# A change to a kernel

A Trainium2 kernel in raw Bass. Each change is traced through the code before it is run; then its result is given, and at the end why.

## The inputs

From the reference program:

~~~python
kernel_name = 'mk_xattn_ffn_d1_seqx_r4_fd9c96'
~~~

The reference program's inputs, by name, type and shape:

~~~text
x: float32 [4, 512, 512]
ctx_2048: float32 [4, 512, 512]
mask_BxSx4224_bf0: bool [4, 512, 1056]
L0_xattn_wq: float32 [512, 512]
L0_xattn_wk: float32 [512, 512]
L0_xattn_wv: float32 [512, 512]
L0_xattn_wo: float32 [512, 512]
L0_ffn_gate_w: float32 [64, 512]
L0_ffn_gate_up_proj: float32 [64, 512, 384]
L0_ffn_down_proj: float32 [64, 192, 512]
L0_ffn_shared_gate_w: float32 [384, 512]
L0_ffn_shared_up_w: float32 [384, 512]
L0_ffn_shared_down_w: float32 [512, 384]
~~~

## The kernel

This version passes the check below. Parts that the changes do not touch are left out, as marked.

~~~python
from contextlib import ExitStack
import numpy as np
import concourse.bass as bass
from concourse import mybir
F32 = mybir.dt.float32
F32R = mybir.dt.float32r
BF16 = mybir.dt.bfloat16
I32 = mybir.dt.int32
U32 = mybir.dt.uint32
ALU = mybir.AluOpType
ACT = mybir.ActivationFunctionType
AX = mybir.AxisListType
P = 128
B, S, D = 4, 512, 512
T = B * S
C = D // P
NT = S // P
KV = 2 * S
E, K, CAP = 64, 6, 128
I = 192
SI = 2 * I
EPS = 1e-5
SCALE = float(D) ** -0.5
ROWS = T + CAP
OVER = float(1 << 20)
BANKS = 4
FIRST = [("xnT", i) for i in range(NT)] + [("q", m) for m in range(C)] + [("k", m) for m in range(C)] + [("v", 0)]
def groups_of(more):
    nxt = more * 1
    return (
        [("pT", n) for n in range(6)] + [("v", 1), ("pT", 6), ("pT", 7), ("v", 2), ("v", 3)]
        + [("av", 0), ("av", 1)] + [("xnT", 0), ("xnT", 1)] * nxt + [("av", 2), ("av", 3)]
        + [("xnT", 2), ("xnT", 3)] * nxt + [("wo", i) for i in range(NT)]
        + [("q", 0), ("q", 1)] * nxt + [("x2T", i) for i in range(NT)] + [("q", 2), ("q", 3)] * nxt
        + ([("logitsT", 0), ("k", 0), ("logits", 0), ("k", 1), ("k", 2), ("k", 3), ("v", 0), ("pos", 0), ("pos", 1)]
           if more else [("logits", 0), ("logits", 1), ("pos", 0), ("tab", 0), ("tabw", 0)])
    )
GROUPS = {"first": FIRST, True: groups_of(True), False: groups_of(False)}
PER = len(GROUPS[True])
assert PER % BANKS == 0
AT = {key: {name: n for n, name in enumerate(groups)} for key, groups in GROUPS.items()}
SPLIT = {key: [g for g in groups if g[0] in ("xnT", "q", "k", "v", "pT", "av", "x2T")]
         for key, groups in GROUPS.items()}
SPLIT_AT = {key: {name: n for n, name in enumerate(groups)} for key, groups in SPLIT.items()}
FIRST_ITEMS = ["gate", "wq'", "wk'", "ctxT'", "wv'"]
ITEMS = ["ctx", "wo", "ctxT'", "wq'", "wk'", "wv'"]
LAST_ITEMS = ["ctx", "wo", "sg", "su", "sd"]
WSLOT = {"wq'": 0, "wk'": 1, "wv'": 0, "wo": 1}
def place(b, key, group):
    return AT[key][group] if key == "first" else len(FIRST) + b * PER + AT[key][group]
def split_place(b, key, group):
    if key == "first":
        return SPLIT_AT[key][group]
    return len(SPLIT["first"]) + b * len(SPLIT[True]) + SPLIT_AT[key][group]
def item_index(key, name):
    if key == "first":
        return FIRST_ITEMS.index(name)
    return len(FIRST_ITEMS) + (ITEMS if key else LAST_ITEMS).index(name)
def item_place(b, key, name):
    return item_index(key, name) + (0 if key == "first" else b * len(ITEMS))
def wait_alone(eng, sem, value, passed):
    eng.wait_ge(sem, value)
    eng.sem_inc(passed, 1)
def attention_and_router(nc, ctx, sem, t, table, x2_rows, second_sum, x2T_kept, kept):
    def sb(name, shape, dt=F32):
        return ctx.enter_context(nc.sbuf_tensor(name, shape, dt))
    def pair(name, shape):
        return sb(name + "_hi", shape, F32R), sb(name + "_lo", shape, F32R)
    ident, slot, rows, own = kept.ident, kept.slot, kept.rows, kept.own
    stage = sb("stage", [P, 2, C * D])
    w = pair("w", [P, 2, C * D])
    gate = sb("gate", [P, C, 2, E], F32R)
# ... lines 73 to 91 left out
    before = sb("before", [P, P], BF16)
    ones = sb("ones", [P, P], BF16)
    iota_e = sb("iota_e", [P, E])
    half = sb("half", [P, NT])
# ... lines 96 to 116 left out
    earlier = sb("earlier", [P, NT + 1, E], BF16)
# ... lines 118 to 121 left out
    def plain(h):
        return h.bitcast(F32)
    def three(operand):
        return tuple(h[:, 0:3, :] for h in operand)
    kept.sg, kept.su = [tuple(h[:, 0:3, :].rearrange("p c n -> p (c n)") for h in k) for k in (kT, ctxT)]
    kept.sd = three(xnT)
    kept.shidT = tuple(h[:, C:C + 3, :] for h in pT)
    kept.x2T = {0: v, 1: v, 2: x2T, 3: x2T}
# ... lines 130 to 134 left out
    bank = ctx.enter_context(nc.psum_tensor("bank", [P, BANKS, 512], F32))
    scores = ctx.enter_context(nc.psum_tensor("scores", [P, 2, KV], F32))
# ... lines 137 to 174 left out
    kept.idx_ready = sem("idx_ready")
    kept.routed = sem("routed")
    kept.x2T_loaded = [sem("x2T_loaded0"), sem("x2T_loaded1")]
    kept.x2_stored, kept.base_stored, kept.pads_stored = x2_stored, base_stored, pads_stored
    kept.item_low, kept.shared_split = item_low, item_place(B - 1, False, "sd") + 1 + 2
    kept.attended = place(B - 1, False, ("av", C - 1)) + 1
    kept.rows_ready, kept.slots_free = rows_ready, slots_free
    kept.sum_cleared = sem("sum_cleared")
    kept.group_full, kept.projected = group_full, place(B - 1, False, ("wo", NT - 1)) + 1
# ... lines 184 to 189 left out
    def flat(operand):
        return tuple(h[:, :, :].rearrange("p c n -> p (c n)") for h in operand)
    def weight(name):
        return tuple(h[:, WSLOT[name], :].rearrange("p (c n) -> p c n", n=D) for h in w)
    def item_dest(name):
        if name in WSLOT:
            return tuple(h[:, WSLOT[name], :] for h in w)
        if name == "gate":
            return gate[:, :, 0, :], gate[:, :, 1, :]
        if name in ("sg", "su"):
            return kept.sg if name == "sg" else kept.su
        if name == "sd":
            return tuple(h.rearrange("p c n -> p (c n)") for h in kept.sd)
        return flat({"ctxT'": ctxT, "ctx": cx}[name])
    def item_stage(key, name):
        to = stage[:, item_index(key, name) % 2, :]
        if name == "gate":
            return to[:, 0:C * E].rearrange("p (c e) -> p c e", e=E)
        return to[:, 0:3 * D] if name in ("sg", "su", "sd") else to
    def split_dest(group):
        kind, n = group
        if kind in ("xnT", "x2T"):
            return tuple(h[:, :, n * P:(n + 1) * P] for h in (xnT if kind == "xnT" else x2T))
        if kind == "pT":
            i, c = n // 2, (n % 2) * 4
            return tuple(h[:, c:c + 4, i * P:(i + 1) * P] for h in pT)
        to = {"q": qT, "k": kT, "v": v, "av": qT}[kind]
        return tuple(h[:, n:n + 1, :] for h in to)
    def bank_of(key, group):
        return bank[:, (AT[key][group] + (0 if key == "first" else len(FIRST))) % BANKS, :]
    def split_source(key, group):
        inner = P if group[0] in ("xnT", "x2T", "pT") else 512
        return bank_of(key, group).rearrange("p (c n) -> p c n", n=inner)
# ... lines 223 to 283 left out
    def gpsimd(pool):
        steps = [0]
        def link(ins):
            steps[0] += 1
            ins.then_inc(pool_step, 1)
            pool.wait_ge(pool_step, steps[0])
# ... lines 290 to 313 left out
        def first_norm(n):
            pool.wait_ge(var_ready, n + 1)
            pool.tensor_tensor(rstd[:, :], veps[:, :], half[:, :], ALU.pow).then_inc(rstd_ready, 1)
        def body(b, more):
            for i in range(NT):
# ... lines 319 to 345 left out
    def scalar(act, two):
        def high_item(b, key, name):
            n = item_index(key, name)
            loads = n // 2 + 1 if key == "first" else b * (len(ITEMS) // 2) + n // 2 + 1
            act.wait_ge(stage_loaded[n % 2], loads * 16)
            act.activation(item_dest(name)[0], item_stage(key, name), ACT.Copy).then_inc(item_high, 1)
        def after(b, key, group):
            act.wait_ge(group_full, place(b, key, group) + 1)
        def high(b, key, group):
            after(b, key, group)
            act.activation(split_dest(group)[0], split_source(key, group), ACT.Copy).then_inc(high_done, 1)
        def exp(b, i):
            act.wait_ge(negmax_ready, b * NT + i + 1)
            act.activation(pbuf[:, i % 2, :], scores[:, i % 2, :], ACT.Exp,
                           bias=negmax[:, i:i + 1], scale=SCALE,
                           accum_out=rowsum[:, i:i + 1]).then_inc(exp_done, 1)
        def body(b, more):
            def h(*groups):
                for group in groups:
                    high(b, more, group)
# ... lines 366 to 385 left out
            else:
                high_item(b, more, "sd")
                act.wait_ge(group_full, kept.projected)
                two.act_weights(act, 0, 2)
                two.act_silu(act, 0)
            if more:
                h(("q", 0), ("q", 1))
            h(*[("x2T", i) for i in range(NT)])
            if not more:
                two.act_high(act, 0)
                two.act_silu(act, 1)
            if more:
                high_item(b, more, "wk'")
                h(("q", 2), ("q", 3))
                high_item(b, more, "wv'")
                h(("k", 0))
            act.wait_ge(negtop_ready, b + 1)
# ... lines 403 to 410 left out
                    h(("k", 1))
            if not more:
                act.wait_ge(hot_ready, 1)
                for i in range(NT):
                    act.activation(hot_tok[:, i * K:(i + 1) * K, :], hot[:, i * K:(i + 1) * K, :], ACT.Copy,
                                   scale=value[:, i:i + 1]).then_inc(hot_tok_ready, 1)
                two.act_silu(act, 2)
                two.act_high(act, 1)
                two.act_high(act, 2)
                act.wait_ge(hot_w_made, 1)
                for n in range(2):
                    act.activation(hot_w[n][:, :, 0, :], hot[:, n * 2 * K:(n + 1) * 2 * K, :],
                                   ACT.Copy).then_inc(hot_w_high, 1)
            if more:
                h(("k", 2), ("k", 3))
            if more:
                h(("v", 0))
                act.wait_ge(x2_stored, (b + 1) * 16 * NT)
                exp(b + 1, 0)
                exp(b + 1, 1)
        for name in ("gate", "wq'"):
            high_item(0, "first", name)
        for i in range(NT):
# ... lines 434 to 448 left out
    def vector(dve, two):
        LINKS = 38
# ... lines 451 to 453 left out
        def link(ins, alone=False):
            step[0] += 1
            ins.then_inc(vec_step, 1)
            if batch[0] is None:
                first[0] = step[0]
                dve.wait_ge(vec_step, step[0])
            elif alone:
                wait_alone(dve, vec_step, batch[0] * LINKS + first[0] + step[0], passed)
            else:
                dve.wait_ge(vec_step, batch[0] * LINKS + first[0] + step[0])
        def low_item(b, key, name):
            dve.wait_ge(item_high, item_place(b, key, name) + 1)
            hi, lo = item_dest(name)
            dve.tensor_tensor(lo, item_stage(key, name), hi.bitcast(F32),
                              ALU.subtract).then_inc(item_low, 1)
        def low(b, key, group):
            dve.wait_ge(high_done, split_place(b, key, group) + 1)
            hi, lo = split_dest(group)
            dve.tensor_tensor(lo, split_source(key, group), hi.bitcast(F32),
                              ALU.subtract).then_inc(group_taken, 1)
        def layernorm_stats(by_tile=False):
            for i in range(NT):
                if by_tile:
                    dve.wait_ge(x_tile_loaded[i], 16)
                last = dve.bn_stats(stats[:, i, :], xn[:, i, :])
            link(last, alone=True)
            for i in range(NT):
                last = dve.bn_aggr(mv[:, i, :], stats[:, i, :])
            link(last)
            dve.tensor_scalar(veps[:, :], mv[:, :, 1], EPS, None, ALU.add).then_inc(var_ready, 1)
        def layernorm_apply():
            for i in range(NT):
                dve.tensor_scalar(xn[:, i, :], xn[:, i, :], mv[:, i, 0:1], rstd[:, i:i + 1],
                                  ALU.subtract, ALU.mult).then_inc(xn_ready, 1)
        def maximum(b, i):
            dve.wait_ge(scores_full, b * NT + i + 1)
            link(dve.reduce_max(mx[:, i:i + 1], scores[:, i % 2, :], AX.X))
            dve.tensor_scalar(negmax[:, i:i + 1], mx[:, i:i + 1], -SCALE, None,
                              ALU.mult).then_inc(negmax_ready, 1)
        def last_routes(b, after):
            products = kept.products
            tmp = products[0][:, 0:3 * E].rearrange("p (a e) -> p a e", e=E)
            two.dve_hid(dve, 0)
            two.dve_weights(dve, 0, 1)
            two.dve_low(dve, 0)
            two.dve_weights(dve, 1, 2)
            low_logits = products[3][:, 0:2 * E].rearrange("p (i e) -> p i e", e=E)
            for n in range(2):
                tiles = (2 * n, 2 * n + 1)
                after(("logits", n))
                sides = bank_of(False, ("logits", n))[:, 0:4 * E].rearrange("p (i h e) -> p i h e", h=2, e=E)
                link(dve.tensor_copy(low_logits, sides[:, :, 1, :]))
# ... lines 506 to 509 left out
            link(last)
            dve.tensor_scalar(negtop[:, :], top8[:, :, 0], -1.0, None, ALU.mult).then_inc(negtop_ready, 1)
            for i in range(NT):
                last = dve.max_index(arg8[:, i, :], top8[:, i, :], logits[:, i, :])
# ... lines 514 to 521 left out
            third = [products[k][:, 0:NT * E].rearrange("p (i e) -> p i e", e=E) for k in range(3)]
            for k in range(3):
                last = dve.tensor_tensor(third[k], hot_of[:, :, 2 * k, :], hot_of[:, :, 2 * k + 1, :], ALU.add)
            link(last)
            link(dve.tensor_tensor(chosen[:, :, :], third[0], third[1], ALU.add))
            dve.tensor_tensor(chosen_b[:, :, :], chosen[:, :, :], third[2], ALU.add).then_inc(chosen_ready, 1)
            two.dve_hid(dve, 1)
            after(("pos", 0))
            pos = bank_of(False, ("pos", 0))[:, 0:NT * E].rearrange("p (i e) -> p i e", e=E)
            for i in range(NT):
                last = dve.tensor_tensor(products[i][:, 0:K * E].rearrange("p (k e) -> p k e", e=E), hot_of[:, i, :, :],
                                         pos[:, i, :].unsqueeze(1).to_broadcast([P, K, E]), ALU.mult)
            link(last)
            dve.nop().then_inc(group_taken, 1)
# ... lines 536 to 538 left out
            link(last)
            for i in range(NT):
                dve.tensor_tensor(at_slot[i // 2][:, (i % 2) * K:(i % 2 + 1) * K, :],
                                  iota_s.unsqueeze(1).to_broadcast([P, K, CAP]),
                                  posk[:, i, :].unsqueeze(2).to_broadcast([P, K, CAP]),
                                  ALU.is_equal).then_inc(slots_hot, 1)
            two.dve_low(dve, 1)
            dve.wait_ge(kept.tab_loaded, 16)
            after(("tab", 0))
            added = bank_of(False, ("tab", 0))[:, 0:E]
            dve.scalar_tensor_tensor(out=tmp[:, 0, :], in0=added, scalar=0.0,
                                     in1=own[:, 0:1].to_broadcast([P, E]), op0=ALU.not_equal, op1=ALU.mult)
            link(dve.tensor_tensor(tmp[:, 1, :], added, kept.tab[:, :, 0], ALU.add))
            link(dve.tensor_tensor(kept.idx_all[:, 0:E], tmp[:, 1, :], tmp[:, 0, :], ALU.subtract))
            dve.nop().then_inc(group_taken, 1)
            dve.nop().then_inc(kept.idx_ready, 1)
            two.dve_hid(dve, 2)
            two.dve_low(dve, 2)
            dve.wait_ge(router_exp, (b + 1) * 2 * NT)
            link(dve.reciprocal(einv[:, :], esum[:, :]))
            link(dve.tensor_tensor(weight_k[:, :, :], e8[:, :, 0:K], einv[:, :].unsqueeze(2).to_broadcast([P, NT, K]),
                                   ALU.mult))
            dve.wait_ge(hot_tok_ready, NT)
            link(dve.tensor_tensor(hot, hot, weight_k[:, :, :].rearrange("p i k -> p (i k)").unsqueeze(2)
                                   .to_broadcast([P, NT * K, E]), ALU.mult))
            dve.nop().then_inc(hot_w_made, 1)
            for n in range(2):
# ... lines 566 to 575 left out
        def body(b, more):
            step[0] = 0
            batch[0] = b
            def after(group):
                dve.wait_ge(group_full, place(b, more, group) + 1)
            def l(*groups):
                for group in groups:
                    low(b, more, group)
            def second_norm(i):
                dve.wait_ge(rstd_ready, b * (NT + 1) + 1 + (1 if more else 0) + i + 1)
                dve.tensor_scalar(x2[:, i, :], res[:, i, :], mv2[:, i, 0:1], rstd2[:, i:i + 1],
                                  ALU.subtract, ALU.mult).then_inc(x2_ready, 1)
            maximum(b, 2)
            l(*[("pT", n) for n in range(4)])
# ... lines 590 to 656 left out
            link(last)
            dve.tensor_scalar(negtop[:, :], top8[:, :, 0], -1.0, None, ALU.mult).then_inc(negtop_ready, 1)
            for i in range(NT):
                last = dve.max_index(arg8[:, i, :], top8[:, i, :], logits[:, i, :])
# ... lines 661 to 732 left out
    def tensor(pe, two):
        def cols(n, width=P):
            return slice(n * width, (n + 1) * width)
        ALL = slice(None)
        def project(b, key, *groups):
            for group in groups:
                kind, m = group
                wt = weight("w" + kind + "'")
                claim(b, key, group)
                if kind == "v":
                    terms = [(at(xnT, ALL, c, cols(m)), at(wt, ALL, c, ALL)) for c in range(C)]
                else:
                    terms = [(at(wt, ALL, c, cols(m)), at(xnT, ALL, c, ALL)) for c in range(C)]
                chain(key, group, terms)
        def at(operand, *index):
            return tuple(h[index] for h in operand)
        def claim(b, key, group):
            pe.wait_ge(group_taken, place(b, key, group) + 1)
        def taken(b, key, group):
            pe.wait_ge(group_taken, place(b, key, group) + 1 + BANKS)
        def item(b, key, name):
            pe.wait_ge(item_low, item_place(b, key, name) + 1 + 2)
        def chain(key, group, terms):
            for n, (still, moving) in enumerate(terms):
                last = product(pe, bank_of(key, group), still, moving, n == 0, n == len(terms) - 1)
            last.then_inc(group_full, 1)
        def transposes(b, key, group, source):
            claim(b, key, group)
            for j in range(4):
                last = pe.transpose(bank_of(key, group)[:, cols(j)], source[:, cols(j)], ident[:, :])
            last.then_inc(group_full, 1)
        def scores_of(b, i):
            if i >= 2:
                pe.wait_ge(exp_done, b * NT + i - 1)
            for half_, keys in ((0, ctxT), (1, kT)):
                for c in range(C):
                    last = product(pe, scores[:, i % 2, cols(half_, S)], at(qT, ALL, c, cols(i)),
                                   at(keys, ALL, c, ALL), c == 0, c == C - 1)
            last.then_inc(scores_full, 1)
        def last_routes(b):
            two.pe_gate(pe, 1)
            for n in range(2):
                claim(b, False, ("logits", n))
                for i in (2 * n, 2 * n + 1):
                    taken(b, False, ("x2T", i))
                    for c in range(C):
                        sides = gate[:, c, :, :].rearrange("p h e -> p (h e)")
                        out = bank_of(False, ("logits", n))[:, cols(i % 2, 2 * E)]
                        pe.matmul(out, x2T[0][:, c, cols(i)], sides, start=c == 0, stop=False)
                        last = pe.matmul(out, x2T[1][:, c, cols(i)], sides, start=False, stop=c == C - 1)
                last.then_inc(group_full, 1)
            two.pe_up(pe, 1)
            pe.wait_ge(chosen_ready, b + 1)
            claim(b, False, ("pos", 0))
            for i in range(NT):
                pos = bank_of(False, ("pos", 0))[:, cols(i, E)]
                pe.matmul(pos, ones[:, :], earlier[:, 0, :], start=True, stop=False)
                for o in range(i):
                    pe.matmul(pos, ones[:, :], chosen_b[:, o, :], start=False, stop=False)
                last = pe.matmul(pos, before[:, :], chosen_b[:, i, :], start=False, stop=True)
            last.then_inc(group_full, 1)
            two.pe_gate(pe, 2)
            two.pe_up(pe, 2)
            claim(b, False, ("tab", 0))
            pe.wait_ge(hot_tok_ready, NT)
            for i in range(NT):
                pe.wait_ge(slots_hot, i + 1)
                for k in range(K):
                    a = i * K + k
                    last = pe.matmul(bank_of(False, ("tab", 0))[:, 0:E], at_slot[i // 2][:, a % (2 * K), :],
                                     hot_tok[:, a, :], start=a == 0, stop=a == NT * K - 1)
            last.then_inc(group_full, 1)
            two.pe_gate(pe, 3)
            two.pe_up(pe, 3)
            two.pe_prologue(pe)
            claim(b, False, ("tabw", 0))
            for a in range(NT * K):
                n = a // (2 * K)
                if a % (2 * K) == 0:
                    pe.wait_ge(hot_w_ready, n + 1)
                last = pe.matmul(bank_of(False, ("tabw", 0))[:, 0:2 * E], at_slot[n][:, a % (2 * K), :],
                                 hot_w[n][:, a % (2 * K), :, :].rearrange("p h e -> p (h e)"),
                                 start=a == 0, stop=a == NT * K - 1)
            last.then_inc(group_full, 1)
        def body(b, more):
            def pT_of(i):
                pe.wait_ge(exp_done, b * NT + i + 1)
                for n in (2 * i, 2 * i + 1):
                    transposes(b, more, ("pT", n), pbuf[:, i % 2, cols(n % 2, 512)])
            def next_xnT(*tiles):
                for i in tiles:
                    pe.wait_ge(xn_ready, (b + 1) * NT + i + 1)
                    transposes(b, more, ("xnT", i), xn[:, i, :])
# ... lines 826 to 858 left out
                taken(b, more, ("xnT", NT - 1))
                item(b, more, "wq'")
                project(b, more, ("q", 0), ("q", 1))
            if not more:
                item(b, more, "sd")
                two.pe_gate(pe, 0)
                two.pe_up(pe, 0)
            for i in range(NT):
                pe.wait_ge(x2_ready, b * NT + i + 1)
                transposes(b, more, ("x2T", i), x2[:, i, :])
            if not more:
                last_routes(b)
                return
# ... lines 872 to 918 left out
    return Programs(sync, gpsimd, scalar, vector, tensor)
def product(pe, out, still, moving, first, last):
    pe.matmul(out, still[0], moving[0], start=first, stop=False)
    pe.matmul(out, still[0], moving[1], start=False, stop=False)
    return pe.matmul(out, still[1], moving[0], start=False, stop=last)
GU = C * 2 * I
HP = 2 * P
RING = 3
EO = 4
PAIRS = [(b, m) for b in (0, B - 1, *range(1, B - 1)) for m in range(3)]
LEAD_PAIRS = 4
LEAD_TILES = 2
TILES_OF = {b: [(b, i) for i in range(NT)] for b in range(B)}
def shared_events():
    events = []
    for b in (0, B - 1, *range(1, B - 1)):
        for n, pair in enumerate(PAIRS):
            if pair[0] == b and n >= LEAD_PAIRS:
                events += [("gate", n), ("up", n)]
        events += [("down", tile) for tile in TILES_OF[b]]
    return [e for e in events if e[0] != "down" or e[1] not in TILES_OF[0][:LEAD_TILES]]
EVENT_AT, BEGUN_AT = {}, {}
# ... lines 941 to 945 left out
EVENT_STEP = {event: step for step, event in EVENT_AT.items()}
SETS = [("shared", tile) for tile in TILES_OF[0][:LEAD_TILES]]
# ... lines 948 to 951 left out
SET_NO = {what: r for r, what in enumerate(SETS)}
assert len(SETS) == E + T // P and len(SETS) % 2 == 0
PIECES = [("gu", 0, 0), ("gu", 0, 1), ("gu", 1, 0), ("gu", 1, 1), ("dn", 0, 0), ("gu", 2, 0), ("gu", 2, 1),
          ("dn", 1, 0), ("gu", 3, 0), ("gu", 3, 1), ("dn", 2, 0)]
LEAD = len(PIECES)
# ... lines 957 to 959 left out
PIECE_NO = {piece: n for n, piece in enumerate(PIECES)}
def experts(nc, ctx, sem, t, table, x2_rows, second_sum, x2T_kept, kept):
    def sb(name, shape, dt=F32):
        return ctx.enter_context(nc.sbuf_tensor(name, shape, dt))
    KB = 256
    gu_raw = sb("gu_raw", [P, RING, GU])
    dn_raw = [sb(f"dn_raw{n}", [P, 2 * D]) for n in range(2)]
    gu = [(sb(f"gu_hi{n}", [P, GU], F32R), sb(f"gu_lo{n}", [P, GU], F32R)) for n in range(2)]
# ... lines 968 to 976 left out
    silu = sb("silu", [P, 2, KB])
# ... lines 978 to 980 left out
    kept.products = products
    xg = sb("xg", [P, 3, D])
    hid = sb("hid", [P, 2, HP])
# ... lines 984 to 986 left out
    xgT = sb("xgT_hi", [P, 2, D], F32R), sb("xgT_lo", [P, 2, D], F32R)
    dn_raw.append(sb("dn_raw2", [P, 2 * D]))
    ident, tab, idx_all = kept.ident, kept.tab, kept.idx_all
    ps_hidT = ctx.enter_context(nc.psum_tensor("ps_hidT", [P, 512], F32))
    ps_xgT = ctx.enter_context(nc.psum_tensor("ps_xgT", [P, 512], F32))
    ps_dn = ctx.enter_context(nc.psum_tensor("ps_dn", [P, 2, 512], F32))
    ps_gu = ctx.enter_context(nc.psum_tensor("ps_gu", [P, 2, 512], F32))
    ps_sh = ctx.enter_context(nc.psum_tensor("ps_sh", [P, 2, 512], F32))
    gu_loaded = [[sem(f"gu_loaded{n}_{part}") for part in range(2)] for n in range(RING)]
    dn_loaded = [sem(f"dn_loaded{n}") for n in range(RING)]
    gathered = [sem(f"gathered{n}") for n in range(3)]
    weights_high = sem("weights_high")
    weights_split = sem("weights_split")
    xgT_full = sem("xgT_full")
    xgT_high = sem("xgT_high")
    xgT_low = sem("xgT_low")
    gu_full = sem("gu_full")
    silu_ready = sem("silu_ready")
    hid_made = sem("hid_made")
# ... lines 1006 to 1008 left out
    sgate_full = sem("sgate_full")
    sup_full = sem("sup_full")
    ssilu_ready = sem("ssilu_ready")
    shid_made = sem("shid_made")
# ... lines 1013 to 1017 left out
    summed = sem("summed")
    def half(part):
        return slice(part * GU // 2, (part + 1) * GU // 2)
    def cols(n, width=P):
        return slice(n * width, (n + 1) * width)
    def pair_banks(n):
        return ps_gu if n in (0, 2) else ps_sh
    def banks_before(n):
        return max(0, n - 2) if n < LEAD_PAIRS else n - 1
    def load_gu(sp, n):
        for part in range(2):
            if n >= RING:
                sp.wait_ge(weights_split, PIECE_NO["gu", n - RING, part] + 1)
            sp.dma_start(gu_raw[:, n % RING, half(part)], t["gate_up"][n][:, half(part)]
                         ).then_inc(gu_loaded[n % RING][part], 16)
    def load_dn(sp, n):
        to = dn_raw[n % RING]
        if n >= RING:
            sp.wait_ge(weights_split, PIECE_NO["dn", n - RING, 0] + 1)
        sp.dma_start(to[:, 0:D], t["down"][n][0:P, :]).then_inc(dn_loaded[n % RING], 16)
        sp.dma_start(to[0:I - P, D:2 * D], t["down"][n][P:I, :]).then_inc(dn_loaded[n % RING], 16)
    def load_x2T(sp, b):
        for h in range(2):
            to = kept.x2T[b][h].rearrange("p c n -> p (c n)") if b >= 2 else \
                kept.x2T[b][h][:, :, :].rearrange("p c n -> p (c n)")
            sp.dma_start(to.bitcast(F32), x2T_kept[b, h]).then_inc(kept.x2T_loaded[b // 2], 16)
    def before_last_rows(sp):
        sp.wait_ge(kept.slots_free, B)
        sp.dma_start(tab[:, :, :].rearrange("p e b -> p (e b)"),
                     table.rearrange("(s e) b -> s (e b)", s=CAP)).then_inc(kept.tab_loaded, 16)
        sp.wait_ge(kept.group_full, kept.attended)
        load_x2T(sp, 0)
        sp.wait_ge(kept.item_low, kept.shared_split)
        load_gu(sp, 0)
        load_dn(sp, 0)
        load_gu(sp, 1)
        load_gu(sp, 2)
# ... lines 1055 to 1076 left out
    def gpsimd(pool):
        def index(what):
            kind, n = what
            n = n if kind == "expert" else E + n[0] * NT + n[1]
            return bass.IndirectOffsetOnAxis(ap=idx_all[:, n:n + 1], axis=0)
        def gather(e):
            if e >= E:
                return
            if e >= 3:
                pool.wait_ge(xgT_full, e - 2)
            pool.indirect_dma_start(out=xg[:, e % 3, :], out_offset=None, in_=x2_rows,
                                    in_offset=index(("expert", e))).then_inc(gathered[e % 3], 16)
        def add_rows(what):
            r = SET_NO[what]
            if r >= 2:
                pool.wait_ge(added[r % 2], r // 2 * 16)
            pool.wait_ge(eo_ready, r + 1)
            pool.indirect_dma_start(out=(t["out"], second_sum)[r % 2], out_offset=index(what),
                                    in_=eo[r % EO], in_offset=None,
                                    compute_op=ALU.add).then_inc(added[r % 2], 16)
        pool.wait_ge(kept.x2_stored, 16 * NT * B)
        pool.wait_ge(kept.base_stored, 16 * NT * (B + 1))
        pool.wait_ge(kept.idx_ready, 1)
        for e in range(3):
            gather(e)
# ... lines 1102 to 1115 left out
        pool.dma_start(t["out"][0:T, :], second_sum[0:T, :],
                       accum_op=ALU.add, max_dma_last_dim=4 * 2048).then_inc(summed, 16)
        pool.wait_ge(summed, 16)
    def act_weights(act, first, past):
        for kind, n, part in PIECES[first:past]:
            if kind == "gu":
                act.wait_ge(gu_loaded[n % RING][part], n // RING * 16 + 16)
                act.activation(gu[n % RING][0][:, half(part)], gu_raw[:, n % RING, half(part)],
                               ACT.Copy).then_inc(weights_high, 1)
            else:
                act.wait_ge(dn_loaded[n % RING], n // RING * 32 + 32)
                hi, raw = dn[n % RING][0], dn_raw[n % RING]
                act.activation(hi[:, 0:D], raw[:, 0:D], ACT.Copy)
                act.activation(hi[0:I - P, D:2 * D], raw[0:I - P, D:2 * D], ACT.Copy).then_inc(weights_high, 1)
    def act_silu(act, n):
        act.wait_ge(sgate_full, n + 1)
        if n >= 2:
            act.wait_ge(shid_made, n - 1)
        act.activation(ssilu[n % 2], pair_banks(n)[:, 0, :], ACT.Silu).then_inc(ssilu_ready, 1)
    def act_high(act, n):
        act.wait_ge(shid_made, n + 1)
        act.activation(kept.shidT[0][:, n % 3, :], shid[n % 2], ACT.Copy).then_inc(shidT_high, 1)
    def scalar(act):
        def high_xgT(e):
            act.wait_ge(xgT_full, e + 1)
            act.activation(xgT[0][:, e % 2, :], ps_xgT[:, :], ACT.Copy).then_inc(xgT_high, 1)
        def high_hidT(e):
            act.wait_ge(hidT_full, e + 1)
            act.activation(hidT[0][:, e % 2, :], ps_hidT[:, 0:HP], ACT.Copy).then_inc(hidT_high, 1)
        def gate(e):
            act.wait_ge(gu_full, e + 1)
            act.activation(silu[:, e % 2, 0:I], ps_gu[:, e % 2, 0:I], ACT.Silu).then_inc(silu_ready, 1)
        def out_rows(what):
            r = SET_NO[what]
            act.wait_ge(dn_full, r + 1)
            if r >= EO:
                act.wait_ge(added[r % 2], (r // 2 - 1) * 16)
            scale = tab[:, what[1], 1:2] if what[0] == "expert" else 1.0
            act.activation(eo[r % EO], ps_dn[:, r % 2, :], ACT.Copy, scale=scale).then_inc(eo_ready, 1)
        act_silu(act, 3)
        high_xgT(0)
        out_rows(("shared", (0, 0)))
        act.wait_ge(kept.routed, 1)
        act_weights(act, 2, 4)
        high_xgT(1)
        act_weights(act, 4, 5)
        gate(0)
        high_xgT(2)
        out_rows(("shared", (0, 1)))
        act_weights(act, 5, 7)
        gate(1)
        high_xgT(3)
        high_hidT(0)
        act_weights(act, 7, LEAD)
        def step(e):
            kind, n = EVENT_AT[e - 1] if e - 1 in EVENT_AT else (None, None)
# ... lines 1172 to 1194 left out
    def subtract(dve, lo, x, hi):
        return dve.tensor_tensor(lo, x, hi.bitcast(F32), ALU.subtract)
    def dve_weights(dve, first, past):
        for kind, n, part in PIECES[first:past]:
            dve.wait_ge(weights_high, PIECE_NO[kind, n, part] + 1)
            if kind == "gu":
                hi, lo = gu[n % RING]
                subtract(dve, lo[:, half(part)], gu_raw[:, n % RING, half(part)],
                         hi[:, half(part)]).then_inc(weights_split, 1)
            else:
                (hi, lo), raw = dn[n % RING], dn_raw[n % RING]
                subtract(dve, lo[:, :], raw[:, 0:D], hi[:, 0:D])
                subtract(dve, hi[I - P:P, D:2 * D], raw[0:I - P, D:2 * D],
                         hi[0:I - P, D:2 * D]).then_inc(weights_split, 1)
    def dve_hid(dve, n):
        dve.wait_ge(ssilu_ready, n + 1)
        dve.wait_ge(sup_full, n + 1)
        if n >= 2:
            dve.wait_ge(shidT_high, n - 1)
        dve.tensor_tensor(shid[n % 2], ssilu[n % 2], pair_banks(n)[:, 1, :],
                          ALU.mult).then_inc(shid_made, 1)
    def dve_low(dve, n):
        dve.wait_ge(shidT_high, n + 1)
        subtract(dve, kept.shidT[1][:, n % 3, :], shid[n % 2],
                 kept.shidT[0][:, n % 3, :]).then_inc(shidT_low, 1)
    def low_xgT(dve, e):
        dve.wait_ge(xgT_high, e + 1)
        subtract(dve, xgT[1][:, e % 2, :], ps_xgT[:, :], xgT[0][:, e % 2, :]).then_inc(xgT_low, 1)
    def dve_prologue(dve):
        low_xgT(dve, 0)
        dve_hid(dve, 3)
    def vector(dve):
        def low_hidT(e):
            dve.wait_ge(hidT_high, e + 1)
            subtract(dve, hidT[1][:, e % 2, :], ps_hidT[:, 0:HP], hidT[0][:, e % 2, :]).then_inc(hidT_low, 1)
        def up(e):
            dve.wait_ge(silu_ready, e + 1)
            dve.tensor_tensor(hid[:, e % 2, 0:I], silu[:, e % 2, 0:I], ps_gu[:, e % 2, I:2 * I], ALU.mult)
            dve.tensor_tensor(hid[:, e % 2, I:HP], silu[:, e % 2, P:I], ps_gu[:, e % 2, I + P:2 * I],
                              ALU.mult).then_inc(hid_made, 1)
        dve_weights(dve, 2, 4)
        low_xgT(dve, 1)
        dve_weights(dve, 4, 5)
        up(0)
        low_xgT(dve, 2)
        dve_weights(dve, 5, 7)
        up(1)
        low_xgT(dve, 3)
        low_hidT(0)
        dve_weights(dve, 7, PIECE_NO["gu", 3, 0] + 1)
        def step(e):
            kind, n = EVENT_AT[e - 1] if e - 1 in EVENT_AT else (None, None)
            if kind == "up":
                dve_hid(dve, n)
            if e + 3 < E:
                dve_weights(dve, PIECE_NO["gu", e + 3, 1], PIECE_NO["gu", e + 3, 1] + 1)
            if e + 2 < E:
                dve_weights(dve, PIECE_NO["dn", e + 2, 0], PIECE_NO["dn", e + 2, 0] + 1)
            if e + 1 < E:
                low_hidT(e + 1)
            if (kind, n) == ("down", TILES_OF[0][-1]):
                dve_low(dve, 3)
            if e + 4 < E:
                dve_weights(dve, PIECE_NO["gu", e + 4, 0], PIECE_NO["gu", e + 4, 0] + 1)
            if e + 2 < E:
                up(e + 2)
            if e + 4 < E:
                low_xgT(dve, e + 4)
            if kind == "up":
                dve_low(dve, n)
        for e in range(E):
            step(e)
    def pe_half(pe, n, side, full, chunks=(0, C)):
# ... lines 1268 to 1270 left out
        if side == 0 and chunks[0] == 0:
            if b != B - 1 and m == 0:
                pe.wait_ge(kept.x2T_loaded[b // 2], 64 if b == 1 else 32)
            if banks_before(n):
                pe.wait_ge(shid_made, banks_before(n))
        w = (kept.sg, kept.su)[side]
        for c in range(*chunks):
            last = product(pe, out, [h[:, c * SI + m * P:c * SI + (m + 1) * P] for h in w],
                           [h[:, c, :] for h in x], c == 0, c == C - 1)
        if chunks[1] == C:
            last.then_inc(full, 1)
    def pe_gate(pe, n, chunks=(0, C)):
        pe_half(pe, n, 0, sgate_full, chunks)
    def pe_up(pe, n, chunks=(0, C)):
        pe_half(pe, n, 1, sup_full, chunks)
    def shared_down(pe, tile):
        b, i = tile
        r = SET_NO["shared", tile]
        if i == 0:
            pe.wait_ge(shidT_low, max(n for n, pair in enumerate(PAIRS) if pair[0] == b) + 1)
        if r >= 2:
            pe.wait_ge(eo_ready, r - 1)
        for m in range(3):
            last = product(pe, ps_dn[:, r % 2, :], [h[:, m, cols(i)] for h in kept.shidT],
                           [h[:, m, :] for h in kept.sd], m == 0, m == 2)
        last.then_inc(dn_full, 1)
    def rows(pe, e):
        pe.wait_ge(gathered[e % 3], e // 3 * 16 + 16)
        if e:
            pe.wait_ge(xgT_low, e)
        for c in range(C):
            last = pe.transpose(ps_xgT[:, cols(c)], xg[:, e % 3, cols(c)], ident[:, :])
        last.then_inc(xgT_full, 1)
    def pe_prologue(pe):
        rows(pe, 0)
        shared_down(pe, (0, 0))
    def tensor(pe):
        def gate_up(e):
            pe.wait_ge(xgT_low, e + 1)
            pe.wait_ge(weights_split, PIECE_NO["gu", e, 1] + 1)
            if e < 2:
                pe.wait_ge(shid_made, 3)
            else:
                pe.wait_ge(hid_made, e - 1)
            w = [h[:, :] for h in gu[e % RING]]
            for c in range(C):
                last = product(pe, ps_gu[:, e % 2, 0:2 * I], [h[:, e % 2, cols(c)] for h in xgT],
                               [h[:, cols(c, 2 * I)] for h in w], c == 0, c == C - 1)
            last.then_inc(gu_full, 1)
        def transpose_hidden(e):
            pe.wait_ge(hid_made, e + 1)
            if e:
                pe.wait_ge(hidT_low, e)
            for c in range(2):
                last = pe.transpose(ps_hidT[:, cols(c)], hid[:, e % 2, cols(c)], ident[:, :])
            last.then_inc(hidT_full, 1)
        def down(e):
            r = SET_NO["expert", e]
            pe.wait_ge(hidT_low, e + 1)
            pe.wait_ge(weights_split, PIECE_NO["dn", e, 0] + 1)
            pe.wait_ge(eo_ready, r - 1)
            out = ps_dn[:, r % 2, :]
            (h_hi, h_lo), (w_hi, w_lo) = [h[:, e % 2, :] for h in hidT], dn[e % RING]
            product(pe, out, (h_hi[:, 0:P], h_lo[:, 0:P]), (w_hi[:, 0:D], w_lo[:, :]), True, False)
            pe.matmul(out, h_hi[:, P:HP], w_hi[:, D:2 * D], start=False, stop=False)
            pe.matmul(out, h_lo[:, P:HP], w_hi[:, D:2 * D], start=False, stop=True).then_inc(dn_full, 1)
        rows(pe, 1)
        gate_up(0)
        rows(pe, 2)
        shared_down(pe, (0, 1))
        gate_up(1)
        rows(pe, 3)
        pe.wait_ge(kept.routed, 1)
        transpose_hidden(0)
        def step(e):
            down(e)
            if e + 1 < E:
                transpose_hidden(e + 1)
            if e + 2 < E:
                gate_up(e + 2)
            if e + 4 < E:
                rows(pe, e + 4)
            (kind, n), chunks = (None, None), (0, C // 2)
            if e in BEGUN_AT:
                kind, n = BEGUN_AT[e]
            elif e in EVENT_AT:
                (kind, n), chunks = EVENT_AT[e], (C // 2, C)
            if kind == "gate":
                pe_gate(pe, n, chunks)
            elif kind == "up":
                pe_up(pe, n, chunks)
            elif kind == "down":
                shared_down(pe, n)
        for e in range(E):
            step(e)
    two = Programs(sync, gpsimd, scalar, vector, tensor)
    two.before_last_rows = before_last_rows
    two.act_weights, two.act_silu, two.act_high = act_weights, act_silu, act_high
    two.dve_weights, two.dve_hid, two.dve_low, two.dve_prologue = dve_weights, dve_hid, dve_low, dve_prologue
    two.pe_gate, two.pe_up, two.pe_prologue = pe_gate, pe_up, pe_prologue
    return two
class Programs:
    def __init__(self, sync, gpsimd, scalar, vector, tensor):
        self.sync, self.gpsimd, self.scalar, self.vector, self.tensor = sync, gpsimd, scalar, vector, tensor
class Kept:
    pass
def build(nc, t):
    table = nc.dram_tensor("table", (E * CAP, 2), F32, kind="Internal").ap()
    x2_rows = nc.dram_tensor("x2_rows", (ROWS, D), F32, kind="Internal").ap()
    second_sum = nc.dram_tensor("second_sum", (ROWS, D), F32, kind="Internal").ap()
    x2T_kept = nc.dram_tensor("x2T_kept", (B - 1, 2, P, C * S), F32, kind="Internal").ap()
    with ExitStack() as ctx:
        def sem(name):
            return ctx.enter_context(nc.semaphore(name))
        kept = Kept()
        kept.ident = ctx.enter_context(nc.sbuf_tensor("ident", [P, P], F32))
        kept.own = ctx.enter_context(nc.sbuf_tensor("own", [P, T // P], F32))
        kept.slot = ctx.enter_context(nc.sbuf_tensor("slot", [P, NT, K], I32))
        kept.rows = ctx.enter_context(nc.sbuf_tensor("rows", [P, NT, K, 2], F32))
        kept.tab = ctx.enter_context(nc.sbuf_tensor("tab", [P, E, 2], F32))
        kept.idx_all = ctx.enter_context(nc.sbuf_tensor("idx_all", [P, E + T // P], I32))
        kept.tab_loaded = sem("tab_loaded")
# ... lines 1393 to 1398 left out
            def _(sp):
                one.sync(sp, two.before_last_rows)
                two.sync(sp)
            @block.gpsimd
            def _(pool):
                one.gpsimd(pool)
                two.gpsimd(pool)
            @block.scalar
            def _(act):
                one.scalar(act, two)
                two.scalar(act)
            @block.vector
            def _(dve):
                one.vector(dve, two)
                two.vector(dve)
            @block.tensor
            def _(pe):
                one.tensor(pe, two)
                two.tensor(pe)
def kernel(x, ctx_2048, mask_BxSx4224_bf0, L0_xattn_wq, L0_xattn_wk, L0_xattn_wv, L0_xattn_wo,
# ... lines 1419 to 1422 left out
    def chunked(w):
        n = w.shape[1]
        return np.ascontiguousarray(w.reshape(-1, P, n).transpose(1, 0, 2).reshape(P, -1))
    def arr(a):
        return np.asarray(a)
# ... lines 1428 to 1445 left out
    t = {name: nc.dram_tensor(name + "_in", a.shape, mybir.dt.from_np(a.dtype), kind="ExternalInput").ap()
         for name, a in arrays.items()}
    t["out"] = nc.dram_tensor("out_rows", (ROWS, D), F32, kind="ExternalOutput").ap()
# ... lines 1449 to 1452 left out
~~~

## The check

Each version is built for the chip and then run in the instruction-level simulator with its race detector on. The run must end, and the outputs must be finite and agree with the reference within bounds. A version can fail by a data race, a semaphore race, a deadlock, NaN or inf, wrong values, a read of memory that it has not written, or a refusal by the build. The simulator fills memory that was never written with NaN and refuses most reads of bytes that still belong to an earlier tile.

## Change 1, to the kernel above

~~~diff
--- before.py
+++ after.py
@@ -393,7 +393,6 @@
             h(*[("x2T", i) for i in range(NT)])
             if not more:
                 two.act_high(act, 0)
-                two.act_silu(act, 1)
             if more:
                 high_item(b, more, "wk'")
                 h(("q", 2), ("q", 3))
@@ -414,6 +413,7 @@
                 for i in range(NT):
                     act.activation(hot_tok[:, i * K:(i + 1) * K, :], hot[:, i * K:(i + 1) * K, :], ACT.Copy,
                                    scale=value[:, i:i + 1]).then_inc(hot_tok_ready, 1)
+                two.act_silu(act, 1)
                 two.act_silu(act, 2)
                 two.act_high(act, 1)
                 two.act_high(act, 2)
@@ -421,6 +421,8 @@
                 for n in range(2):
                     act.activation(hot_w[n][:, :, 0, :], hot[:, n * 2 * K:(n + 1) * 2 * K, :],
                                    ACT.Copy).then_inc(hot_w_high, 1)
+                act.wait_ge(kept.idx_ready, 1)
+                two.act_weights(act, 2, 4)
             if more:
                 h(("k", 2), ("k", 3))
             if more:
@@ -496,7 +498,6 @@
             two.dve_hid(dve, 0)
             two.dve_weights(dve, 0, 1)
             two.dve_low(dve, 0)
-            two.dve_weights(dve, 1, 2)
             low_logits = products[3][:, 0:2 * E].rearrange("p (i e) -> p i e", e=E)
             for n in range(2):
                 tiles = (2 * n, 2 * n + 1)
@@ -525,7 +526,7 @@
             link(last)
             link(dve.tensor_tensor(chosen[:, :, :], third[0], third[1], ALU.add))
             dve.tensor_tensor(chosen_b[:, :, :], chosen[:, :, :], third[2], ALU.add).then_inc(chosen_ready, 1)
-            two.dve_hid(dve, 1)
+            two.dve_weights(dve, 1, 2)
             after(("pos", 0))
             pos = bank_of(False, ("pos", 0))[:, 0:NT * E].rearrange("p (i e) -> p i e", e=E)
             for i in range(NT):
@@ -542,7 +543,7 @@
                                   iota_s.unsqueeze(1).to_broadcast([P, K, CAP]),
                                   posk[:, i, :].unsqueeze(2).to_broadcast([P, K, CAP]),
                                   ALU.is_equal).then_inc(slots_hot, 1)
-            two.dve_low(dve, 1)
+            two.dve_hid(dve, 1)
             dve.wait_ge(kept.tab_loaded, 16)
             after(("tab", 0))
             added = bank_of(False, ("tab", 0))[:, 0:E]
@@ -552,6 +553,7 @@
             link(dve.tensor_tensor(kept.idx_all[:, 0:E], tmp[:, 1, :], tmp[:, 0, :], ALU.subtract))
             dve.nop().then_inc(group_taken, 1)
             dve.nop().then_inc(kept.idx_ready, 1)
+            two.dve_low(dve, 1)
             two.dve_hid(dve, 2)
             two.dve_low(dve, 2)
             dve.wait_ge(router_exp, (b + 1) * 2 * NT)
@@ -770,7 +772,7 @@
                                    at(keys, ALL, c, ALL), c == 0, c == C - 1)
             last.then_inc(scores_full, 1)
         def last_routes(b):
-            two.pe_gate(pe, 1)
+            two.pe_up(pe, 0)
             for n in range(2):
                 claim(b, False, ("logits", n))
                 for i in (2 * n, 2 * n + 1):
@@ -781,6 +783,7 @@
                         pe.matmul(out, x2T[0][:, c, cols(i)], sides, start=c == 0, stop=False)
                         last = pe.matmul(out, x2T[1][:, c, cols(i)], sides, start=False, stop=c == C - 1)
                 last.then_inc(group_full, 1)
+            two.pe_gate(pe, 1)
             two.pe_up(pe, 1)
             pe.wait_ge(chosen_ready, b + 1)
             claim(b, False, ("pos", 0))
@@ -862,7 +865,6 @@
             if not more:
                 item(b, more, "sd")
                 two.pe_gate(pe, 0)
-                two.pe_up(pe, 0)
             for i in range(NT):
                 pe.wait_ge(x2_ready, b * NT + i + 1)
                 transposes(b, more, ("x2T", i), x2[:, i, :])
@@ -1023,7 +1025,7 @@
     def pair_banks(n):
         return ps_gu if n in (0, 2) else ps_sh
     def banks_before(n):
-        return max(0, n - 2) if n < LEAD_PAIRS else n - 1
+        return max(0, n - 1)
     def load_gu(sp, n):
         for part in range(2):
             if n >= RING:
@@ -1155,11 +1157,10 @@
         act_silu(act, 3)
         high_xgT(0)
         out_rows(("shared", (0, 0)))
+        gate(0)
+        high_xgT(1)
         act.wait_ge(kept.routed, 1)
-        act_weights(act, 2, 4)
-        high_xgT(1)
         act_weights(act, 4, 5)
-        gate(0)
         high_xgT(2)
         out_rows(("shared", (0, 1)))
         act_weights(act, 5, 7)
@@ -1220,25 +1221,25 @@
     def low_xgT(dve, e):
         dve.wait_ge(xgT_high, e + 1)
         subtract(dve, xgT[1][:, e % 2, :], ps_xgT[:, :], xgT[0][:, e % 2, :]).then_inc(xgT_low, 1)
+    def up(dve, e):
+        dve.wait_ge(silu_ready, e + 1)
+        dve.tensor_tensor(hid[:, e % 2, 0:I], silu[:, e % 2, 0:I], ps_gu[:, e % 2, I:2 * I], ALU.mult)
+        dve.tensor_tensor(hid[:, e % 2, I:HP], silu[:, e % 2, P:I], ps_gu[:, e % 2, I + P:2 * I],
+                          ALU.mult).then_inc(hid_made, 1)
     def dve_prologue(dve):
         low_xgT(dve, 0)
         dve_hid(dve, 3)
+        dve_weights(dve, 2, 4)
+        up(dve, 0)
+        low_xgT(dve, 1)
     def vector(dve):
         def low_hidT(e):
             dve.wait_ge(hidT_high, e + 1)
             subtract(dve, hidT[1][:, e % 2, :], ps_hidT[:, 0:HP], hidT[0][:, e % 2, :]).then_inc(hidT_low, 1)
-        def up(e):
-            dve.wait_ge(silu_ready, e + 1)
-            dve.tensor_tensor(hid[:, e % 2, 0:I], silu[:, e % 2, 0:I], ps_gu[:, e % 2, I:2 * I], ALU.mult)
-            dve.tensor_tensor(hid[:, e % 2, I:HP], silu[:, e % 2, P:I], ps_gu[:, e % 2, I + P:2 * I],
-                              ALU.mult).then_inc(hid_made, 1)
-        dve_weights(dve, 2, 4)
-        low_xgT(dve, 1)
         dve_weights(dve, 4, 5)
-        up(0)
         low_xgT(dve, 2)
         dve_weights(dve, 5, 7)
-        up(1)
+        up(dve, 1)
         low_xgT(dve, 3)
         low_hidT(0)
         dve_weights(dve, 7, PIECE_NO["gu", 3, 0] + 1)
@@ -1257,7 +1258,7 @@
             if e + 4 < E:
                 dve_weights(dve, PIECE_NO["gu", e + 4, 0], PIECE_NO["gu", e + 4, 0] + 1)
             if e + 2 < E:
-                up(e + 2)
+                up(dve, e + 2)
             if e + 4 < E:
                 low_xgT(dve, e + 4)
             if kind == "up":
@@ -1301,22 +1302,24 @@
         for c in range(C):
             last = pe.transpose(ps_xgT[:, cols(c)], xg[:, e % 3, cols(c)], ident[:, :])
         last.then_inc(xgT_full, 1)
+    def gate_up(pe, e):
+        pe.wait_ge(xgT_low, e + 1)
+        pe.wait_ge(weights_split, PIECE_NO["gu", e, 1] + 1)
+        if e < 2:
+            pe.wait_ge(shid_made, 3)
+        else:
+            pe.wait_ge(hid_made, e - 1)
+        w = [h[:, :] for h in gu[e % RING]]
+        for c in range(C):
+            last = product(pe, ps_gu[:, e % 2, 0:2 * I], [h[:, e % 2, cols(c)] for h in xgT],
+                           [h[:, cols(c, 2 * I)] for h in w], c == 0, c == C - 1)
+        last.then_inc(gu_full, 1)
     def pe_prologue(pe):
         rows(pe, 0)
         shared_down(pe, (0, 0))
+        gate_up(pe, 0)
+        rows(pe, 1)
     def tensor(pe):
-        def gate_up(e):
-            pe.wait_ge(xgT_low, e + 1)
-            pe.wait_ge(weights_split, PIECE_NO["gu", e, 1] + 1)
-            if e < 2:
-                pe.wait_ge(shid_made, 3)
-            else:
-                pe.wait_ge(hid_made, e - 1)
-            w = [h[:, :] for h in gu[e % RING]]
-            for c in range(C):
-                last = product(pe, ps_gu[:, e % 2, 0:2 * I], [h[:, e % 2, cols(c)] for h in xgT],
-                               [h[:, cols(c, 2 * I)] for h in w], c == 0, c == C - 1)
-            last.then_inc(gu_full, 1)
         def transpose_hidden(e):
             pe.wait_ge(hid_made, e + 1)
             if e:
@@ -1334,11 +1337,9 @@
             product(pe, out, (h_hi[:, 0:P], h_lo[:, 0:P]), (w_hi[:, 0:D], w_lo[:, :]), True, False)
             pe.matmul(out, h_hi[:, P:HP], w_hi[:, D:2 * D], start=False, stop=False)
             pe.matmul(out, h_lo[:, P:HP], w_hi[:, D:2 * D], start=False, stop=True).then_inc(dn_full, 1)
-        rows(pe, 1)
-        gate_up(0)
         rows(pe, 2)
         shared_down(pe, (0, 1))
-        gate_up(1)
+        gate_up(pe, 1)
         rows(pe, 3)
         pe.wait_ge(kept.routed, 1)
         transpose_hidden(0)
@@ -1347,7 +1348,7 @@
             if e + 1 < E:
                 transpose_hidden(e + 1)
             if e + 2 < E:
-                gate_up(e + 2)
+                gate_up(pe, e + 2)
             if e + 4 < E:
                 rows(pe, e + 4)
             (kind, n), chunks = (None, None), (0, C // 2)
~~~

### Trace

1. Diff in order:
- ACT: `act_silu(act, 1)` moves behind the `hot_tok` copies. `wait_ge(kept.idx_ready, 1)` and `act_weights(act, 2, 4)` are added after the `hot_w` copies (`gu[1]` hi, `weights_high`).
- DVE: `dve_weights(1, 2)` moves behind `chosen_b`, `dve_hid(1)` behind `slots_hot`, `dve_low(1)` behind `idx_ready`.
- PE: `pe_up(0)` moves behind the x2T transposes, `pe_gate(1)` behind the logits.
- `banks_before` becomes `max(0, n - 1)` (waits on `shid_made`).
- ACT experts: `gate(0)` and `high_xgT(1)` now stand before the `routed` wait; `act_weights(2, 4)` is gone from there.
- DVE prologue gains `dve_weights(2, 4)`, `up(dve, 0)`, `low_xgT(1)`. PE prologue gains `gate_up(pe, 0)`, `rows(pe, 1)`. `up` and `gate_up` change scope and take the engine as an argument.

2. Names: is every call of `up` and `gate_up` given its engine? `up(dve, 1)`, `up(dve, e + 2)`, `up(dve, 0)`, `gate_up(pe, 1)`, `gate_up(pe, e + 2)` and `gate_up(pe, 0)` all are. Both functions sit in `experts`, where `gu`, `hid`, `xgT` and `product` are visible. ACT's `gate(0)` stays the local closure. No engine gets an operand of a new kind.

3. Lead banks. Pairs 0 and 2 use `ps_gu`, pairs 1 and 3 use `ps_sh`.
- n=0 and n=1: no `shid_made` wait, and each is the first of the pairs to use its banks.
- n=2: the wait is `shid_made >= 1`, which is `dve_hid(0)`, the last reader of pair 0. That hid itself waited for silu 0.
- n=3: the wait is `shid_made >= 2`, which is `dve_hid(1)`.
- n=4: 3, as before (the old expression already gave n-1). It needs pair 3 out of `ps_sh`. PE reaches it after `gate_up(pe, 1)`, whose `xgT_low >= 2` comes from `low_xgT(dve, 1)`, behind `dve_hid(dve, 3)` in the prologue. Covered.
- n=5 and beyond, to the last pair, take the same n-1 and the same steady steps as before the change.
Within a pair, gate and up write different banks, so silu reading `[:, 0]` does not meet up writing `[:, 1]`.

4. Does the later `pe_up(0)` make a cycle? `act_high(act, 0)` waits for `shid_made >= 1`; `dve_hid(0)` needs `ssilu_ready >= 1` and `sup_full >= 1`. PE's `pe_up(0)` now needs the x2T transposes issued. Those claim banks freed by the wo readers and need `x2_ready`. ACT copies the x2T high halves before `act_high(act, 0)`, so the logits' `taken` is not behind it. No cycle.

5. Pair 1. `pe_gate(1)` and `pe_up(1)` come before the wait for `chosen_ready`. ACT does four `hot_tok` copies, then silu 1 (`sgate_full >= 2`), then silu 2. DVE first gives the four `slots_hot`, then takes hid 1 (`ssilu_ready >= 2`, `sup_full >= 2`).
- PE's tab group needs `hot_tok_ready` 4 and `slots_hot` 4, both before any wait on pair 1.
- PE's gate 2 needs only `shid_made` 1. Silu 2 needs `sgate_full >= 3` and `shid_made >= 1`. Gate 3 needs `shid_made` 2 and follows tab.
This runs. The place where `hot_ready` is raised lies in a left-out part, but the move adds no wait ahead of it on ACT.

6. Can the shid slots be overwritten early? `act_high(1)` waits for `shid_made >= 2`, and `dve_low(1)` for `shidT_high >= 2`. `dve_hid(2)` writes `shid[0]` after `shidT_high >= 1`, with `dve_low(0)` before it on DVE and the waits of `link` in between. `dve_hid(3)` writes `shid[1]` after `shidT_high >= 2`, and silu 3 writes `ssilu[1]` after `shid_made >= 2`. The slots close.

7. Weight pieces. DVE's order is piece 0, piece 1, then 2 and 3 in the prologue, then 4: `PIECES[4:5]` is dn 0. ACT's order is 0,1 then 2,3 then 4. `gate_up(pe, 0)` needs `weights_split >= 2`, met by piece 1 behind `chosen_ready`. `gate_up(pe, 1)` needs `PIECE_NO["gu", 1, 1] + 1` = 4, met in the prologue. The raw `gu` loads for experts 0 to 2 need no expert progress. The counters stay monotone.

8. Prologue cycle. PE: gate 3, up 3, `rows(pe, 0)`, `shared_down`, `gate_up(pe, 0)`, `rows(pe, 1)`, tabw. ACT: hot_w copies, pieces 2 and 3, silu 3, `high_xgT(0)`, out_rows, `gate(0)`, `high_xgT(1)`, then `routed`. DVE: `low_xgT(dve, 0)`, hid 3, pieces 2 and 3, `up(dve, 0)`, `low_xgT(dve, 1)`.
- `gate_up(pe, 0)` waits for `xgT_low` 1 and `shid_made` 3; the DVE has both without needing gate_up.
- `gate(0)` needs `gu_full` 1, `up` needs `silu_ready` 1, and `low_xgT(dve, 1)` needs `rows(pe, 1)`.
- Each arrow points backwards, provided the DVE prologue is called before its wait for tabw. The call is in a left-out line of `last_routes`. If it stood behind that wait, PE and DVE would block each other. The printed PE side calls its prologue ahead of tabw.

9. PSUM overlays. `bank` is 4 banks and `scores` 4, already all 8; `ps_hidT`, `ps_xgT`, `ps_dn`, `ps_gu` and `ps_sh` are 8 more, so the two sets must share storage. In declaration order `ps_hidT` would be bank 0, `ps_xgT` bank 1, `ps_dn` banks 2 and 3, and `ps_gu`/`ps_sh` the scores. FIRST has 13 groups; tabw is index 27, so (27 + 13) % 4 = 0. Under that mapping tabw meets only `ps_hidT`, whose first writer `transpose_hidden(0)` still stands behind `wait_ge(kept.routed, 1)`. The newly early `rows(pe, 1)` uses bank 1 after `xgT_low >= 1`, and `gate_up(pe, 0)` uses a scores bank after `shid_made >= 3`. The expert 1 and dn 0 accesses outside these are unmoved.

10. SBUF overlays. Buffers may share bytes as well, and `kept.products` is defined in left-out lines. The SBUF writes newly ahead of `routed` are `gu[1]` hi and lo, `silu[:, 0]`, `hid[:, 0]` and `xgT[:, 1]`. Could one hold data still live then (`at_slot`, `hot_w`, `tmp`)? If `gu[1]` holds `products`, its printed late use is `tmp`, in the idx computation. ACT waits for `idx_ready` behind those linked reads, and DVE's own writes follow in order. The gate tile's last reader is the logits group, whose `group_full` the DVE awaited far earlier. A use of `tmp` in the left-out tabw tail would be a hazard, but none is printed.

11. Links. `LINKS = 38` counts `link` calls; none of the moved calls goes through `link`, so the `vec_step` targets hold. The first expert row scaled by `tab` stays after ACT's `routed` wait.

12. Weighing: no printed line yields a fault. The riskiest new access is the early write of `gu[1]` before `routed`, closed as far as visible by `act.wait_ge(kept.idx_ready, 1)`. Next is `gate_up(pe, 0)` into `ps_gu`, closed by `pe.wait_ge(shid_made, 3)`. The expectation is a pass, with residual risk of a data race through an unseen overlay.

Verdict before the run: it passes the check (chance of passing: 66 in 100).

### Result

The version passed the check.

## Why change 1 passed

A near version failed with a data race:

~~~text
PsumBankConflict: PSUM bank conflict (core 0): PE WRITE(ps_sh) and the earlier Activation READ(ps_sh) both use PSUM bank 6, partitions 0-31, and nothing orders them: the earlier instruction is Activation instruction #213 and engine PE is only synchronized with Activation instructions through #212.
Prior Instruction I-1789 : ACT Activation wait:S[sgate_full]>=2 out=[dt.float32@ssilu1_set:[[512, 128], [1, 512]]] in=[dt.float32@ps_sh_set:[[1024, 128], [1, 512]], 0, 1, 0] func=ActivationFunctionType.Silu  update:S[ssilu_ready]++1
[cut]
~~~

From that version to this one:

~~~diff
--- before.py
+++ after.py
@@ -995,5 +995,5 @@
     ps_gu = ctx.enter_context(nc.psum_tensor("ps_gu", [P, 2, 512], F32))
     ps_sh = ctx.enter_context(nc.psum_tensor("ps_sh", [P, 2, 512], F32))
-    gu_loaded = [sem(f"gu_loaded{n}") for n in range(RING)]
+    gu_loaded = [[sem(f"gu_loaded{n}_{part}") for part in range(2)] for n in range(RING)]
     dn_loaded = [sem(f"dn_loaded{n}") for n in range(RING)]
     gathered = [sem(f"gathered{n}") for n in range(3)]
@@ -1026,9 +1026,11 @@
         return ps_gu if n in (0, 2) else ps_sh
     def banks_before(n):
-        return max(0, n - 2) if n < LEAD_PAIRS else n - 1
+        return max(0, n - 1)
     def load_gu(sp, n):
-        if n >= RING:
-            sp.wait_ge(weights_split, PIECE_NO["gu", n - RING, 1] + 1)
-        sp.dma_start(gu_raw[:, n % RING, :], t["gate_up"][n]).then_inc(gu_loaded[n % RING], 16)
+        for part in range(2):
+            if n >= RING:
+                sp.wait_ge(weights_split, PIECE_NO["gu", n - RING, part] + 1)
+            sp.dma_start(gu_raw[:, n % RING, half(part)], t["gate_up"][n][:, half(part)]
+                         ).then_inc(gu_loaded[n % RING][part], 16)
     def load_dn(sp, n):
         to = dn_raw[n % RING]
@@ -1120,6 +1122,5 @@
         for kind, n, part in PIECES[first:past]:
             if kind == "gu":
-                if part == 0:
-                    act.wait_ge(gu_loaded[n % RING], n // RING * 16 + 16)
+                act.wait_ge(gu_loaded[n % RING][part], n // RING * 16 + 16)
                 act.activation(gu[n % RING][0][:, half(part)], gu_raw[:, n % RING, half(part)],
                                ACT.Copy).then_inc(weights_high, 1)
~~~

The easiest break is `pe_gate(pe, 3)`, which rewrites bank 0 of `ps_sh` after pair 1 used it. Silu 1 reads `pair_banks(n)[:, 0, :]`, and `dve_hid(1)` waits for it. In the old kernel `two.dve_hid(dve, 1)` stood before the `slots_hot` increments. Silu 1 itself stood before the `hot_tok` copies on ACT. PE waits for both `hot_tok_ready` and `slots_hot` in the tab group, so PE was behind silu 1 and hid 1 although `banks_before(3)` gave only 1.

The change moves hid 1 behind `slots_hot` and silu 1 behind the `hot_tok` copies. The tab waits then order nothing about pair 1. `return max(0, n - 1)` gives 2 for n=3, so PE waits for hid 1, which waited for silu 1. The Trainium skill (PSUM page) makes two engines in one bank and quadrant a collision, so this wait is needed.

The near version kept `max(0, n - 2) if n < LEAD_PAIRS`, so gate 3 waited for `shid_made` 1, hid 0 only. Its message names the `ps_sh` read with `S[sgate_full]>=2`, which is silu 1, in bank 6. PE was synchronized only through #212, likely the last `hot_tok` copy, which stands directly before silu 1 (#213). The PE write is likely gate 3's; the message does not name its instruction. The other differing lines, the split `gu_loaded`, concern SBUF loads. The rule comes from the message and the skill page.

The trace in hindsight. The forecast was right. Step 3 decided it: `banks_before(3)` is 2, that is `dve_hid(1)`, and step 5 adds that gate 3 "follows tab". The trace did not note that the old protection ran through `hot_tok_ready` and `slots_hot`, nor that the new value is what replaces it, and step 12 ranked the `gu[1]` write as riskiest.

Recounted: (27 + 13) % 4 = 0 for tabw. The bank order guessed in step 9 puts `ps_sh` at banks 6 and 7, and the message's bank 6 agrees.

Step 8 rested on a left-out call site, and step 10 on an unseen overlay of `products`. The pass settles both for the simulator; on a chip they are not run.

To carry over. When a consumer such as `dve_hid(1)` moves behind a semaphore increment that another engine waits for, look for bank reuse that this increment protected only by order, and recount the explicit wait for that reuse.
